# A change to a kernel

A Trainium2 kernel in Tile. Each change is traced through the code before it is run; then its result is given, and at the end why.

## The inputs

From the reference program:

~~~python
kernel_name = 'mk_adaln_ffn_d2_seqx_r4_dd6d52'
~~~

The reference program's inputs, by name, type and shape:

~~~text
x: float32 [128, 64, 1024]
cond_128: float32 [128, 128]
fside_S_0: float32 [64]
L0_cond_W0: float32 [128, 128]
L0_cond_b0: float32 [128]
L0_cond_W1: float32 [128, 128]
L0_cond_b1: float32 [128]
L0_cond_W2: float32 [128, 8]
L0_cond_b2: float32 [8]
L0_cond_weight: float32 [8, 64, 64, 1]
L0_cond_bias_k: float32 [8, 64]
L0_ffn_A: float32 [1024, 128]
L0_ffn_B: float32 [1024, 128]
L0_ffn_bias: float32 [1024]
L1_cond_weight: float32 [64, 16, 9]
L1_cond_c_weight: float32 [64, 128]
L1_ffn_W_up: float32 [1024, 1024]
L1_ffn_gate_w: float32 [4, 1024]
L1_ffn_expert_bias: float32 [4]
L1_ffn_lora_A: float32 [4, 8, 1024]
L1_ffn_lora_B: float32 [4, 1024, 8]
~~~

## The kernel

This version passes the check below.

~~~python
from contextlib import ExitStack
import numpy as np
import concourse.bass as bass
import concourse.tile as tile
from concourse import mybir
from concourse.masks import make_identity
from concourse._compat import with_exitstack
F32 = mybir.dt.float32
AF = mybir.ActivationFunctionType
ALU = mybir.AluOpType
AX = mybir.AxisListType
PSUM = bass.MemoryType.PSUM
P = 128
NB, CH, L = 128, 64, 1024
NPAIR = NB // 2
GP = 2
NG = NPAIR // GP
NC = L // P
Q = 8
GC = 16
NGC = CH // GC
BG = 2 * NGC
PAD = 4
E, R = 4, 8
ER = E * R
GL = E + ER
HC = NC // 2
H = P // 2
N = 512
GT = 64
NX = 3
NBD = 3
FIRST = 4
PLAIN = 2
PK = tuple(np.cumsum([0, P, P, 1, 1, P, 8, 8, CH, CH, E]).tolist())
@with_exitstack
def block(ctx: ExitStack, tc: tile.TileContext, a: dict, out: bass.AP):
    nc = tc.nc
    const = ctx.enter_context(tc.tile_pool(name="const", bufs=1))
    xpool = ctx.enter_context(tc.tile_pool(name="xpool", bufs=8))
    xtp = ctx.enter_context(tc.tile_pool(name="xtp", bufs=3))
    ps = ctx.enter_context(tc.tile_pool(name="ps", bufs=4, space=PSUM))
    psb = ctx.enter_context(tc.tile_pool(name="psb", bufs=1, space=PSUM))
    xbp = ctx.enter_context(tc.tile_pool(name="xbp", bufs=2))
    x1d = ctx.enter_context(tc.tile_pool(name="x1d", bufs=NX, space=bass.MemoryType.DRAM))
    bcp = ctx.enter_context(tc.tile_pool(name="bcp", bufs=3))
    z0p = ctx.enter_context(tc.tile_pool(name="z0p", bufs=2))
    cvp = ctx.enter_context(tc.tile_pool(name="cvp", bufs=1))
    ytp = ctx.enter_context(tc.tile_pool(name="ytp", bufs=2))
    sp = ctx.enter_context(tc.tile_pool(name="sp", bufs=2))
    sums = ctx.enter_context(tc.tile_pool(name="sums", bufs=1))
    tmp = ctx.enter_context(tc.tile_pool(name="tmp", bufs=1))
    dram = ctx.enter_context(tc.tile_pool(name="dram", bufs=1, space=bass.MemoryType.DRAM))
    ET = mybir.EngineType
    ctx.enter_context(tc.manual_schedule(engines={ET.PE, ET.Pool, ET.SP, ET.Activation, ET.DVE}))
    def bank(name):
        return ps.tile([P, 512], F32, tag="bank", name=name)
    def loaded(name, shape, src=None, tag=None, eng=nc.sync):
        t = const.tile(shape, F32, tag=tag or name, name=name)
        eng.dma_start(t, a[name] if src is None else src)
        return t
    ident = const.tile([P, P], F32, name="ident")
    make_identity(nc, ident)
    xs, xts, bds, aggbs, ctxs = {}, {}, {}, {}, {}
    def load_x(pr, eng=nc.gpsimd):
        xts[pr] = xtp.tile([P, NC, P], F32, tag="xt", name=f"xt{pr}")
        xs[pr] = xpool.tile([P, L], F32, tag="x", name=f"x{pr}")
        eng.dma_start(xts[pr], a["xt"][pr])
        eng.dma_start(xs[pr], a["x"][pr])
    BD = []
    for i in range(NBD):
        t = const.tile([P, GP, 2, CH], F32, name=f"bd{i}")
        nc.vector.memset(t, 0.0)
        BD.append(t)
    pk = const.tile([P, PK[-1]], F32, name="pk")
    nc.sync.dma_start(pk[:, : PK[4]], a["pk"][:, : PK[4]])
    nc.sync.dma_start(pk[:, PK[4] :], a["pk"][:, PK[4] :])
    condT, w0, b0, b1, w1, w2, b2, cwT, fs, ebias = (pk[:, f:t] for f, t in zip(PK, PK[1:]))
    warm = const.tile([P, 1], F32, name="warm")
    nc.vector.memset(warm, 0.0)
    nc.scalar.activation(warm, warm, AF.Gelu)
    bk = loaded("bias_k", [8, CH])
    bt = loaded("B", [P, NC, P])
    load_x(0, nc.sync)
    at = loaded("AT", [P, L])
    wk = loaded("wk", [P, 8, 2, CH], eng=nc.scalar)
    W, W12 = {}, []
    def load_w(name, eng):
        W[name] = const.tile([P, HC, N], F32, name=f"w{name}")
        eng.dma_start(W[name], a[f"w{name}"])
    def load_w12(eng):
        for h in range(2):
            W12.append(tmp.tile([P, HC // 2, N], F32, tag=f"tmp{h}", name=f"w12_{h}"))
            eng.dma_start(W12[h], a["w12"][:, h * HC // 2 : (h + 1) * HC // 2])
    def w_sum(name, x, y):
        W[name] = const.tile([P, HC, N], F32, name=f"w{name}")
        if "12" not in (x, y):
            nc.vector.tensor_tensor(W[name], W[x], W[y], ALU.subtract)
            return
        for h in range(2):
            part = slice(h * HC // 2, (h + 1) * HC // 2)
            u, w = (W12[h] if n == "12" else W[n][:, part] for n in (x, y))
            nc.vector.tensor_tensor(W[name][:, part], u, w, ALU.subtract)
    X = []
    for i in range(NX):
        t = cvp.tile([P, BG, P + 1], F32, tag=f"X{i}", name=f"X{i}")
        nc.gpsimd.memset(t[0 : P // 2, :, 0:1], 0.0)
        nc.gpsimd.memset(t[P // 2 : P, :, P : P + 1], 0.0)
        X.append(t)
    att = const.tile([P, 4, 32], F32, name="att")
    nc.gpsimd.memset(att, 0.0)
    ones = const.tile([P, P], F32, name="ones")
    nc.gpsimd.memset(ones, 1.0)
    rank = const.tile([P, E], F32, name="rank")
    for e in range(E):
        nc.gpsimd.memset(rank[:, e : e + 1], float(E - e))
    sel = const.tile([P, FIRST, CH, 2], F32, name="sel")
    nc.vector.tensor_copy(
        sel,
        ident[:, : 2 * FIRST].rearrange("p (t b) -> p t b", b=2).unsqueeze(2).to_broadcast([P, FIRST, CH, 2]),
    )
    fold = const.tile([P, GL], F32, name="fold")
    nc.vector.tensor_tensor(fold, ident[:, :GL], ident[:, GT : GT + GL], ALU.add)
    aggd = dram.tile([NB, CH, CH], F32, name="aggd")
    ctxd = dram.tile([NB, CH], F32, name="ctxd")
    aggbd = dram.tile([NB, CH], F32, name="aggbd")
    def load_cond(g):
        if g * GP >= FIRST:
            bds[g] = BD[g % NBD]
            for b in range(2):
                nc.sync.dma_start(
                    bds[g].rearrange("(r two) t b o -> two r t b o", two=2)[b, :, :, b, :],
                    aggd.rearrange("(t two) r o -> two r t o", two=2)[b, :, g * GP : (g + 1) * GP],
                )
            load_rows(g, aggbs, aggbd, "ab")
        load_rows(g, ctxs, ctxd, "cx")
    def load_rows(g, tiles, src, tag):
        tiles[g] = bcp.tile([P, GP, 2, CH], F32, tag=tag, name=f"{tag}{g}")
        nc.sync.dma_start(
            tiles[g].rearrange("p t b o -> p (t b o)"),
            src[2 * g * GP : 2 * (g + 1) * GP].rearrange("b o -> (b o)").unsqueeze(0).partition_broadcast(P),
        )
    def mlp(w, h, b, name):
        p = bank(f"p{name}")
        nc.tensor.matmul(p[:, :NB], w, h, start=True, stop=True)
        o = const.tile([P, NB], F32, tag=name, name=name)
        nc.scalar.activation(o, p[:, :NB], AF.Gelu, bias=b)
        return o
    def spare(j, name):
        return psb.tile([P, N], F32, tag=f"pb{j}", name=name)
    def busy(p, n):
        for _ in range(n):
            nc.tensor.matmul(p[:, :P], ident, ident, start=True, stop=True)
    def condition():
        idle = spare(0, "idle")
        busy(idle, 3)
        h = mlp(w0, condT, b0, "h0")
        busy(idle, 1)
        h = mlp(w1, h, b1, "h1")
        busy(idle, 1)
        p = bank("plogit")
        nc.tensor.matmul(p[:, :8], h, w2, start=True, stop=True)
        lg = const.tile([P, 8], F32, name="lg0")
        nc.vector.tensor_tensor(lg, p[:, :8], b2, ALU.add)
        nmx = const.tile([P, 1], F32, name="nmx")
        nc.vector.tensor_reduce(nmx, lg, AX.X, ALU.max, negate=True)
        ex = const.tile([P, 8], F32, name="ex")
        nc.scalar.activation(ex, lg, AF.Exp, bias=nmx)
        context_all()
        b_row(range(3))
        sm = const.tile([P, 1], F32, name="sm")
        nc.vector.tensor_reduce(sm, ex, AX.X, ALU.add)
        rs = const.tile([P, 1], F32, name="rs")
        nc.vector.reciprocal(rs, sm)
        nc.vector.tensor_scalar(att[:, :, :8], ex.unsqueeze(1).to_broadcast([P, 4, 8]), rs, None, ALU.mult)
    def turn_att():
        p = bank("pattT")
        nc.tensor.transpose(p[:, :P], att.rearrange("p j k -> p (j k)"), ident)
        nc.scalar.copy(attT, p[:, :P])
    def b_row(chunks):
        if 0 in chunks:
            sums_of_b.append(spare(2, "pbs8"))
        for c in chunks:
            nc.tensor.matmul(sums_of_b[0][:8, :P], ones[:, :8], bt[:, c], start=c == 0, stop=c == NC - 1)
        if NC - 1 in chunks:
            nc.scalar.copy(bs8, sums_of_b[0][:8, :P])
    def b_column():
        p = spare(3, "pbsum")
        nc.tensor.matmul(p[:, :1], bs8[:1, :], ones[:1, :1], start=True, stop=True)
        nc.scalar.copy(bsum, p[:, :1])
    attx, bdx, mv = {}, {}, {}
    def own_att(pr):
        p = bank(f"pattx{pr}")
        nc.tensor.matmul(p[:, :8], sel[:, pr].rearrange("p o b -> p (o b)"), att[:, 0, :8], start=True, stop=True)
        attx[pr] = const.tile([P, 8], F32, name=f"attx{pr}")
        nc.vector.tensor_copy(attx[pr], p[:, :8])
    def own_bias(pr):
        mv[pr] = const.tile([8, 2, CH], F32, name=f"mv{pr}")
        for b in range(2):
            nc.scalar.activation(mv[pr][:, b], bk, AF.Copy, scale=attT[:8, 2 * pr + b : 2 * pr + b + 1])
    def own_bd(pr):
        bdx[pr] = const.tile([P, 2, CH], F32, name=f"bdx{pr}")
        for k in range(8):
            w = attx[pr][:, k : k + 1]
            if k == 0:
                nc.vector.tensor_scalar(bdx[pr], wk[:, k], w, None, ALU.mult)
            else:
                nc.vector.scalar_tensor_tensor(bdx[pr], wk[:, k], w, bdx[pr], ALU.mult, ALU.add)
    bs8 = const.tile([8, P], F32, name="bs8")
    attT = const.tile([P, NB], F32, name="attT")
    bsum = const.tile([P, 1], F32, name="bsum")
    def context_all():
        p = spare(1, "pctx")
        nc.tensor.matmul(p[:, :CH], condT, cwT, start=True, stop=True)
        o = const.tile([NB, CH], F32, name="ctx")
        nc.vector.tensor_tensor(o, p[:, :CH], fs, ALU.add)
        nc.sync.dma_start(ctxd, o)
    def agg_b_all():
        p = bank("paggb")
        nc.tensor.matmul(p[:, :CH], attT[:8, :], bk, start=True, stop=True)
        o = const.tile([NB, CH], F32, name="aggb")
        nc.scalar.copy(o, p[:, :CH])
        aggs.append((aggbd, o))
    aggs = []
    def agg_all():
        first = ytp.tile([NB, 4, 512], F32, tag="yt", name="agg0")
        second = [xpool.tile([NB, 2, 512], F32, tag="x", name=f"agg1{j}") for j in range(2)]
        to = aggd.rearrange("b i o -> b (i o)").rearrange("b (j h n) -> h b j n", j=4, h=2)
        aggs.extend([(to[0], first), (to[1][:, :2], second[0]), (to[1][:, 2:], second[1])])
        for h in range(2):
            ps4 = [spare(j, f"pagg{h}_{j}") for j in range(4)]
            for j in range(4):
                rows = slice(32 * j, 32 * (j + 1))
                nc.tensor.matmul(ps4[j], attT[rows, :], wa[rows, h], start=True, stop=True)
            for j in range(4):
                to = second[j // 2][:, j % 2] if h else first[:, j]
                if j % 2:
                    nc.scalar.copy(to, ps4[j])
                else:
                    nc.vector.tensor_copy(to, ps4[j])
            yield
    def agg_out():
        for to, agg in aggs:
            nc.sync.dma_start(to, agg)
    xbs, z0s, yts, opened, sums_of_b = {}, {}, {}, {}, []
    diffs, pms, m2s, pcs = {}, {}, {}, {}
    def layer0_in(pr):
        xt = xts.pop(pr)
        pxb = bank(f"pxb{pr}")
        for c in range(NC):
            nc.tensor.matmul(pxb[:, :P], xt[:, c, :], bt[:, c, :], start=(c == 0), stop=(c == NC - 1))
        xb = xbp.tile([P, P], F32, tag="xb", name=f"xb{pr}")
        nc.scalar.copy(xb, pxb[:, :P])
        xbs[pr] = xb
    def layer0_mix(pr):
        g, t = pr // GP, pr % GP
        own = pr < FIRST
        pz = bank(f"pz{pr}")
        bd = bdx[pr] if own else bds[g][:, t]
        nc.tensor.matmul(pz[:, :P], xbs.pop(pr), bd.rearrange("p b o -> p (b o)"), start=True, stop=not own)
        z0 = z0p.tile([P, P], F32, tag="z0", name=f"z0_{pr}")
        to = z0.rearrange("k (o b) -> k b o", b=2)
        pzv = pz[:, :P].rearrange("k (b o) -> k b o", b=2)
        if own:
            nc.tensor.matmul(pz[:, :P], bs8, mv[pr].rearrange("k b o -> k (b o)"), start=False, stop=True)
            nc.scalar.copy(to, pzv)
        else:
            nc.vector.scalar_tensor_tensor(to, aggbs[g][:, t], bsum, pzv, ALU.mult, ALU.add)
        z0s[pr] = z0
    def layer0_out(pr, then=None):
        x, z0 = xs[pr], z0s.pop(pr)
        xt = X[pr % NX]
        d = x1d.tile([Q, P, P], F32, tag="x1d", name=f"x1d{pr}")
        dv = d.rearrange("q (c g) m -> (q c) g m", g=BG)
        h = P // 2
        for hf in range(2):
            cols = slice(hf * 512, (hf + 1) * 512)
            qs = slice(hf * Q // 2, (hf + 1) * Q // 2)
            pd = bank(f"pd{pr}_{hf}")
            nc.tensor.matmul(pd, z0, at[:, cols], start=True, stop=True)
            nc.vector.tensor_tensor(x[:, cols], pd, x[:, cols], ALU.add)
            nc.sync.dma_start(
                d[qs].rearrange("q r m -> r q m"), x[:, cols].rearrange("r (q m) -> r q m", m=P)
            )
        if then:
            then()
        nc.sync.dma_start(xt[h:, :, :P], dv[:h])
        nc.sync.dma_start(xt[:h, :, 1 : P + 1], dv[h:])
    def blocks(pr, b, g, first):
        skip = first // 2
        run = X[pr % NX][:, 2 * g + b, skip : skip + P]
        return run.rearrange("p (m two) -> p two m", two=2)[:, first - skip]
    def by_group(v):
        return v.rearrange("m (g q o) -> m g q o", g=NGC, q=Q)
    def context(pr, b, rows=slice(0, P)):
        v = ctxs[pr // GP][rows, pr % GP, b].rearrange("m (g o) -> m g o", g=NGC)
        return v.unsqueeze(2).to_broadcast([v.shape[0], NGC, Q, GC])
    def differences(pr):
        xt = X[pr % NX]
        diffs[pr] = tmp.tile([P, BG, 2, H], F32, tag=f"tmp{pr % 2}", name=f"df{pr}")
        at_even, at_odd, after = (
            xt[:, :, s : s + P].rearrange("p g (m two) -> p g m two", two=2)[:, :, :, i]
            for s, i in ((0, 0), (0, 1), (1, 1))
        )
        nc.gpsimd.tensor_tensor(diffs[pr][:, :, 0], at_even, at_odd, ALU.subtract)
        nc.gpsimd.tensor_tensor(diffs[pr][:, :, 1], after, at_odd, ALU.subtract)
    def shared_in(pr):
        pm = bank(f"pm{pr}")
        for g in range(NGC):
            for b in range(2):
                nc.tensor.matmul(
                    pm[b * H : (b + 1) * H, g * P : (g + 1) * P],
                    blocks(pr, b, g, 1),
                    wsum[:, g],
                    start=True,
                    stop=True,
                )
        pms[pr] = pm
    def shared_out(pr):
        pm = pms.pop(pr)
        m2 = const.tile([P, 2, 512], F32, tag=("wk", "wa")[pr % 2], name=f"m2_{pr}")
        for b in range(2):
            half = slice(b * H, (b + 1) * H)
            nc.vector.tensor_tensor(by_group(m2[half, b]), by_group(pm[half]), context(pr, b, half), ALU.add)
        for b in range(2):
            half, other = slice(b * H, (b + 1) * H), slice((1 - b) * H, (2 - b) * H)
            nc.scalar.copy(m2[other, b], m2[half, b])
        m2s[pr] = m2
    def conv_in(pr, b):
        pc = pcs[pr, b] = bank(f"pc{pr}_{b}")
        for g in range(NGC):
            cols = slice(g * P, (g + 1) * P)
            if pr < PLAIN:
                for s in range(2):
                    for o in range(2):
                        nc.tensor.matmul(
                            pc[o * H : (o + 1) * H, cols],
                            blocks(pr, b, g, o + s),
                            ws[:, g, s],
                            start=(s == 0),
                            stop=(s == 1),
                        )
            else:
                for o in range(2):
                    nc.tensor.matmul(
                        pc[o * H : (o + 1) * H, cols],
                        diffs[pr][:, 2 * g + b, o],
                        ws[:, g, o],
                        start=True,
                        stop=True,
                    )
    def conv_out(pr, b):
        if pr % 2 == 0 and b == 0:
            yts[pr // 2] = ytp.tile([P, 2, Q, P], F32, tag="yt", name=f"yt{pr // 2}")
        yt = yts[pr // 2][:, pr % 2]
        nc.vector.tensor_tensor(
            yt.rearrange("m q (o g two) -> m two g q o", two=2, g=NGC)[:, b],
            by_group(pcs.pop((pr, b))),
            context(pr, b) if pr < PLAIN else by_group(m2s[pr][:, b]),
            ALU.add,
        )
    def conv(pr):
        for b in range(2):
            conv_in(pr, b)
            conv_out(pr, b)
    def product(to, yt, w, first=True):
        for c in range(HC):
            nc.tensor.matmul(
                to, yt[:, c], w[:, c], start=first and c == 0, stop=c == HC - 1, skip_group_check=not first
            )
    def halves(d):
        yt = yts[d]
        return [[yt[:, t, h * HC : (h + 1) * HC] for h in range(2)] for t in range(2)]
    def ffn_a(d):
        opened[d] = [psb.tile([P, N], F32, tag=f"pb{i}", name=f"pb{i}_{d}") for i in range(4)]
        product(opened[d][0], halves(d)[0][0], W["11"])
        v = sums.tile([P, N], F32, tag="v", name=f"v{d}")
        nc.scalar.copy(v, opened[d][0])
        return v
    def ffn_sums(d):
        (a0, a1), (b0, b1) = halves(d)
        s = [sums.tile([P, HC, P], F32, tag=f"s{i}", name=f"s{i}_{d}") for i in range(4)]
        nc.gpsimd.tensor_tensor(s[0], b0, b1, ALU.add)
        nc.gpsimd.tensor_tensor(s[1], s[0], a0, ALU.subtract)
        nc.gpsimd.tensor_tensor(s[2], a0, b0, ALU.subtract)
        nc.gpsimd.tensor_tensor(s[3], a1, s[1], ALU.subtract)
        return s
    def gate_in(d):
        yt = yts[d]
        pg = bank(f"pg{d}")
        for c in range(NC):
            rows = slice(c % 2 * GT, (c % 2 + 1) * GT)
            nc.tensor.matmul(
                pg[rows, : 2 * P].rearrange("m (t r) -> m t r", t=2),
                gl[:, c, :],
                yt[:, :, c],
                start=c < 2,
                stop=c >= NC - 2,
            )
        zg = sp.tile([P, 2, P], F32, tag="zg", name=f"zg{d}")
        nc.scalar.copy(zg.rearrange("p t r -> p (t r)"), pg[:, : 2 * P])
        return zg
    def gate(d, zg):
        pt = bank(f"pgt{d}")
        for t in range(2):
            nc.tensor.matmul(pt[:, t * GL : (t + 1) * GL], zg[:, t], fold, start=True, stop=True)
        pv = pt[:, : 2 * GL].rearrange("p (t c) -> p t c", t=2)
        lg = sp.tile([P, 2, E], F32, tag="lg", name=f"lg{d}")
        nc.vector.tensor_tensor(lg, pv[:, :, :E], ebias.unsqueeze(1).to_broadcast([P, 2, E]), ALU.add)
        mx = sp.tile([P, 2], F32, tag="mx", name=f"mx{d}")
        nc.vector.tensor_reduce(mx, lg, AX.X, ALU.max)
        sc = sp.tile([P, 2, E], F32, tag="sc", name=f"sc{d}")
        nc.vector.tensor_tensor(sc, lg, mx.unsqueeze(2).to_broadcast([P, 2, E]), ALU.is_equal)
        nc.vector.tensor_tensor(sc, sc, rank.unsqueeze(1).to_broadcast([P, 2, E]), ALU.mult)
        ms = sp.tile([P, 2], F32, tag="ms", name=f"ms{d}")
        nc.vector.tensor_reduce(ms, sc, AX.X, ALU.max)
        oh = sp.tile([P, 2, E], F32, tag="oh", name=f"oh{d}")
        nc.vector.tensor_tensor(oh, sc, ms.unsqueeze(2).to_broadcast([P, 2, E]), ALU.is_equal)
        zm = sp.tile([P, 2, 2, E, R], F32, tag="zm", name=f"zm{d}")
        for h in range(2):
            nc.vector.tensor_tensor(
                zm[:, :, h],
                pv[:, :, E:].rearrange("p t (e r) -> p t e r", e=E),
                oh.unsqueeze(3).to_broadcast([P, 2, E, R]),
                ALU.mult,
            )
        return zm
    def turn(d, zm):
        p = bank(f"pzt{d}")
        nc.tensor.transpose(p[:, :P], zm.rearrange("p t h e r -> p (t h e r)"), ident)
        zt = sp.tile([P, P], F32, tag="zt", name=f"zt{d}")
        nc.scalar.copy(zt, p[:, :P])
        return zt
    def ffn(d, v, s):
        (a0, a1), (b0, b1) = halves(d)
        p = opened.pop(d)
        xa, xb = xs.pop(2 * d), xs.pop(2 * d + 1)
        lo, hi = slice(0, N), slice(N, L)
        if d:
            product(p[0], a1, W["21"], False)
        zg = gate_in(d)
        if 2 * d + 2 < NPAIR:
            shared_in(2 * d + 2)
            shared_out(2 * d + 2)
        product(p[1], s[1], W["T2"])
        u2 = sums.tile([P, N], F32, tag="u2", name=f"u2_{d}")
        nc.vector.tensor_tensor(u2, p[1], v, ALU.add)
        zm = gate(d, zg)
        product(p[2], s[2], W["T3"])
        u3 = sums.tile([P, N], F32, tag="u3", name=f"u3_{d}")
        nc.vector.tensor_tensor(u3, p[2], u2, ALU.add)
        nc.gpsimd.tensor_tensor(xa[:, hi], xa[:, hi], u2, ALU.add)
        nc.gpsimd.tensor_tensor(xb[:, lo], xb[:, lo], u2, ALU.add)
        nc.gpsimd.tensor_tensor(xb[:, hi], xb[:, hi], u3, ALU.add)
        product(p[3], s[0], W["T1"])
        zt = turn(d, zm)
        nc.vector.tensor_tensor(xb[:, hi], p[3], xb[:, hi], ALU.add)
        product(p[2], b1, W["-T4"], False)
        product(p[3], s[3], W["22"], False)
        del yts[d]
        last = bank(f"pl{d}")
        for j, to in enumerate((p[0], p[3], p[2], last)):
            rows = slice(j * ER, (j + 1) * ER)
            nc.tensor.matmul(to, zt[rows, :], lb[rows, :], start=j == 3, stop=True, skip_group_check=j < 3)
        for x, cols, part in ((xa, lo, p[0]), (xa, hi, p[3]), (xb, lo, p[2]), (xb, hi, last)):
            nc.vector.tensor_tensor(x[:, cols], part, x[:, cols], ALU.add)
            if part is p[3]:
                nc.sync.dma_start(out[2 * d], xa)
        nc.sync.dma_start(out[2 * d + 1], xb)
    def add_fbias(pr, eng):
        eng.tensor_tensor(xs[pr], xs[pr], fbias, ALU.add)
    def layer0(pr):
        layer0_in(pr)
        layer0_mix(pr)
        layer0_out(pr)
    def between(d, A, B, a, b):
        ahead = A < NPAIR
        conv_in(a, 0)
        conv_in(a, 1)
        shared_in(b)
        conv_out(a, 0)
        conv_out(a, 1)
        if ahead:
            layer0_in(A)
        shared_out(b)
        if ahead:
            layer0_in(B)
            layer0_mix(A)
        conv_in(b, 0)
        conv_in(b, 1)
        conv_out(b, 0)
        conv_out(b, 1)
        if ahead:
            layer0_out(A)
            layer0_mix(B)
        v = ffn_a(d)
        if ahead:
            layer0_out(B)
        return v
    condition()
    fbias = loaded("ffn_bias", [P, L], a["ffn_bias"].unsqueeze(0).partition_broadcast(P), eng=nc.scalar)
    xts[1] = xtp.tile([P, NC, P], F32, tag="xt", name="xt1")
    nc.scalar.dma_start(xts[1], a["xt"][1])
    wa = loaded("wa", [P, 2, 512], eng=nc.scalar)
    xs[1] = xpool.tile([P, L], F32, tag="x", name="x1")
    nc.scalar.dma_start(xs[1], a["x"][1])
    ws = loaded("ws", [P, NGC, 2, P], eng=nc.scalar)
    own_att(0)
    own_att(1)
    turn_att()
    b_row(range(3, NC))
    own_bias(0)
    layer0_in(0)
    own_bd(0)
    add_fbias(0, nc.vector)
    layer0_mix(0)
    b_column()
    agg_b_all()
    layer0_out(0, lambda: load_x(2, nc.sync))
    own_bd(1)
    add_fbias(1, nc.vector)
    own_bias(1)
    load_cond(0)
    load_w("11", nc.sync)
    add_fbias(2, nc.gpsimd)
    layer0_in(1)
    agg = agg_all()
    next(agg)
    layer0_mix(1)
    own_att(2)
    def rest():
        load_w("21", nc.sync)
        load_cond(1)
    layer0_out(1, rest)
    load_w12(nc.sync)
    load_w("22", nc.sync)
    load_x(3, nc.sync)
    gl = loaded("gl", [P, NC, GT])
    lb = loaded("lb", [P, N])
    add_fbias(3, nc.gpsimd)
    next(agg)
    own_bd(2)
    own_bias(2)
    conv(0)
    own_att(3)
    own_bd(3)
    own_bias(3)
    layer0(2)
    v = ffn_a(0)
    w_sum("T1", "12", "11")
    conv(1)
    w_sum("T2", "22", "T1")
    load_x(4)
    load_x(5)
    product(opened[0][0], halves(0)[0][1], W["21"], False)
    layer0(3)
    w_sum("T3", "22", "12")
    w_sum("-T4", "21", "T2")
    agg_out()
    wsum = const.tile([P, NGC, P], F32, tag="sel", name="wsum")
    nc.gpsimd.tensor_tensor(wsum, ws[:, :, 0], ws[:, :, 1], ALU.add)
    for d in range(NPAIR // 2):
        pairs = [pr for pr in (2 * d + 4, 2 * d + 5) if pr < NPAIR]
        more = 2 * d + 2 < NPAIR
        s = ffn_sums(d)
        if more:
            differences(2 * d + 2)
        if pairs:
            load_cond(d + 2)
        for pr in pairs:
            add_fbias(pr, nc.gpsimd)
        if more:
            differences(2 * d + 3)
        ffn(d, v, s)
        for pr in (2 * d + 6, 2 * d + 7):
            if pr < NPAIR:
                load_x(pr)
        if more:
            v = between(d + 1, 2 * d + 4, 2 * d + 5, 2 * d + 2, 2 * d + 3)
def _by_rows(v):
    v = v.reshape(2, NGC, GC, *v.shape[2:])
    return np.moveaxis(v, (2, 1, 0), (0, 1, 2)).reshape(P, *v.shape[3:])
def _by_channel(w, axis):
    return np.take(w, np.arange(CH).reshape(NGC, GC).T.ravel(), axis)
def _phased(w):
    return w.reshape(*w.shape[:-1], P, Q).swapaxes(-1, -2).reshape(w.shape)
def _rows(w):
    n = w.shape[0]
    return _phased(w).T.reshape(Q, P, n).transpose(1, 0, 2)
def _even_first(w):
    return np.concatenate([w[0::2], w[1::2]])
def _taps(w):
    ws = np.zeros((Q, GC, NGC, 2, Q, GC), w.dtype)
    for g in range(NGC):
        own = w[g * GC : (g + 1) * GC]
        for s in range(2):
            for p in range(Q):
                for q in range(Q):
                    k = Q * s + p - q
                    if 0 <= k < w.shape[2]:
                        ws[p, :, g, s, q, :] = own[:, :, k].T
    return ws.reshape(P, NGC, 2, P)
def kernel(**inputs):
    import concourse.bacc as bacc
    from concourse.bass_utils import run_bass_kernel_spmd
    i = {k: np.asarray(v) for k, v in inputs.items()}
    x = _phased(np.stack([_by_rows(i["x"][2 * t : 2 * t + 2]) for t in range(NPAIR)]))
    w = _by_channel(_by_channel(i["L0_cond_weight"][..., 0], 1), 2).transpose(2, 0, 1)[..., None]
    wup = _even_first(_phased(_rows(i["L1_ffn_W_up"])))
    lora_b = _phased(i["L1_ffn_lora_B"].transpose(0, 2, 1).reshape(ER, L))
    lora_a = i["L1_ffn_lora_A"].reshape(ER, L)
    arrays = {
        "x": x,
        "xt": x.reshape(NPAIR, P, NC, P).transpose(0, 3, 2, 1),
        "pk": np.concatenate(
            [
                i["cond_128"].T,
                i["L0_cond_W0"],
                i["L0_cond_b0"][:, None],
                i["L0_cond_b1"][:, None],
                i["L0_cond_W1"],
                i["L0_cond_W2"],
                np.tile(i["L0_cond_b2"], (P, 1)),
                i["L1_cond_c_weight"].T,
                np.tile(i["fside_S_0"], (P, 1)),
                np.tile(i["L1_ffn_expert_bias"], (P, 1)),
            ],
            1,
        ),
        "wk": np.stack(
            [np.pad(w, ((0, 0),) * 3 + ((b, 1 - b),)) for b in range(2)], 1
        ).reshape(P, 8, CH, 2).swapaxes(2, 3),
        "wa": np.pad(
            w[..., 0].swapaxes(0, 1).reshape(8, 4, 1024).swapaxes(0, 1), ((0, 0), (0, 24), (0, 0))
        ).reshape(P, 2, 512),
        "bias_k": _by_channel(i["L0_cond_bias_k"], 1),
        "AT": _phased(i["L0_ffn_A"].T),
        "B": _rows(i["L0_ffn_B"].T),
        "ffn_bias": _phased(i["L0_ffn_bias"]),
        "ws": _taps(i["L1_cond_weight"]),
        "gl": np.pad(
            _even_first(_rows(np.concatenate([i["L1_ffn_gate_w"], lora_a]))), ((0, 0), (0, 0), (0, GT - GL))
        ),
        **{
            f"w{h + 1}{k + 1}": wup[:, h * HC : (h + 1) * HC, k * N : (k + 1) * N]
            for h in range(2)
            for k in range(2)
        },
        "lb": np.concatenate([lora_b[:, :N], lora_b[:, N:]] * 2),
    }
    arrays = {k: np.ascontiguousarray(v) for k, v in arrays.items()}
    nc = bacc.Bacc("TRN2", target_bir_lowering=False, num_devices=1)
    aps = {
        k: nc.dram_tensor(f"in_{k}", v.shape, mybir.dt.from_np(v.dtype), kind="ExternalInput").ap()
        for k, v in arrays.items()
    }
    out = nc.dram_tensor("out", (NPAIR, P, L), F32, kind="ExternalOutput").ap()
    with tile.TileContext(nc) as tc:
        block(tc, aps, out)
    r = run_bass_kernel_spmd(nc, [{f"in_{k}": v for k, v in arrays.items()}], core_ids=[0])
    got = r.results[0]["out"].reshape(NPAIR, GC, NGC, 2, Q, P)
    return np.ascontiguousarray(got.transpose(0, 3, 2, 1, 5, 4)).reshape(NB, CH, L)
~~~

## The check

Each version is built for the chip and then run in the instruction-level simulator with its race detector on. The run must end, and the outputs must be finite and agree with the reference within bounds. A version can fail by a data race, a semaphore race, a deadlock, NaN or inf, wrong values, a read of memory that it has not written, or a refusal by the build. The simulator fills memory that was never written with NaN and refuses most reads of bytes that still belong to an earlier tile. Tile gives a tile its slot at its first write; tiles of one tag take their slots in the order in which the code first writes them, while other ready work may be reordered; a deadlock over slots is found when the kernel is built.

## Change 1, to the kernel above

~~~diff
--- before.py
+++ after.py
@@ -167,7 +167,6 @@
         ex = const.tile([P, 8], F32, name="ex")
         nc.scalar.activation(ex, lg, AF.Exp, bias=nmx)
         context_all()
-        b_row(range(3))
         sm = const.tile([P, 1], F32, name="sm")
         nc.vector.tensor_reduce(sm, ex, AX.X, ALU.add)
         rs = const.tile([P, 1], F32, name="rs")
@@ -177,13 +176,11 @@
         p = bank("pattT")
         nc.tensor.transpose(p[:, :P], att.rearrange("p j k -> p (j k)"), ident)
         nc.scalar.copy(attT, p[:, :P])
-    def b_row(chunks):
-        if 0 in chunks:
-            sums_of_b.append(spare(2, "pbs8"))
-        for c in chunks:
-            nc.tensor.matmul(sums_of_b[0][:8, :P], ones[:, :8], bt[:, c], start=c == 0, stop=c == NC - 1)
-        if NC - 1 in chunks:
-            nc.scalar.copy(bs8, sums_of_b[0][:8, :P])
+    def b_row():
+        p = spare(2, "pbs8")
+        for c in range(NC):
+            nc.tensor.matmul(p[:8, :P], ones[:, :8], bt[:, c], start=c == 0, stop=c == NC - 1)
+        nc.scalar.copy(bs8, p[:8, :P])
     def b_column():
         p = spare(3, "pbsum")
         nc.tensor.matmul(p[:, :1], bs8[:1, :], ones[:1, :1], start=True, stop=True)
@@ -242,7 +239,7 @@
     def agg_out():
         for to, agg in aggs:
             nc.sync.dma_start(to, agg)
-    xbs, z0s, yts, opened, sums_of_b = {}, {}, {}, {}, []
+    xbs, z0s, yts, opened = {}, {}, {}, {}
     diffs, pms, m2s, pcs = {}, {}, {}, {}
     def layer0_in(pr):
         xt = xts.pop(pr)
@@ -431,7 +428,7 @@
         zt = sp.tile([P, P], F32, tag="zt", name=f"zt{d}")
         nc.scalar.copy(zt, p[:, :P])
         return zt
-    def ffn(d, v, s):
+    def ffn(d, v, s, then=None):
         (a0, a1), (b0, b1) = halves(d)
         p = opened.pop(d)
         xa, xb = xs.pop(2 * d), xs.pop(2 * d + 1)
@@ -442,6 +439,8 @@
         if 2 * d + 2 < NPAIR:
             shared_in(2 * d + 2)
             shared_out(2 * d + 2)
+        if then:
+            then()
         product(p[1], s[1], W["T2"])
         u2 = sums.tile([P, N], F32, tag="u2", name=f"u2_{d}")
         nc.vector.tensor_tensor(u2, p[1], v, ALU.add)
@@ -505,60 +504,62 @@
     xs[1] = xpool.tile([P, L], F32, tag="x", name="x1")
     nc.scalar.dma_start(xs[1], a["x"][1])
     ws = loaded("ws", [P, NGC, 2, P], eng=nc.scalar)
+    load_x(2, nc.sync)
     own_att(0)
     own_att(1)
     turn_att()
-    b_row(range(3, NC))
     own_bias(0)
     layer0_in(0)
+    b_row()
     own_bd(0)
     add_fbias(0, nc.vector)
+    own_bd(1)
     layer0_mix(0)
+    load_w("11", nc.scalar)
     b_column()
     agg_b_all()
-    layer0_out(0, lambda: load_x(2, nc.sync))
-    own_bd(1)
-    add_fbias(1, nc.vector)
     own_bias(1)
     load_cond(0)
-    load_w("11", nc.sync)
+    layer0_out(0)
+    load_w12(nc.sync)
+    add_fbias(1, nc.vector)
     add_fbias(2, nc.gpsimd)
     layer0_in(1)
     agg = agg_all()
     next(agg)
     layer0_mix(1)
     own_att(2)
-    def rest():
-        load_w("21", nc.sync)
-        load_cond(1)
-    layer0_out(1, rest)
-    load_w12(nc.sync)
-    load_w("22", nc.sync)
+    own_att(3)
+    load_cond(1)
+    layer0_out(1, lambda: load_w("22", nc.sync))
+    load_w("21", nc.sync)
     load_x(3, nc.sync)
     gl = loaded("gl", [P, NC, GT])
     lb = loaded("lb", [P, N])
     add_fbias(3, nc.gpsimd)
+    wsum = const.tile([P, NGC, P], F32, tag="sel", name="wsum")
+    nc.gpsimd.tensor_tensor(wsum, ws[:, :, 0], ws[:, :, 1], ALU.add)
     next(agg)
     own_bd(2)
     own_bias(2)
+    layer0_in(2)
     conv(0)
-    own_att(3)
+    layer0_mix(2)
+    layer0_out(2)
+    w_sum("T1", "12", "11")
     own_bd(3)
     own_bias(3)
-    layer0(2)
     v = ffn_a(0)
-    w_sum("T1", "12", "11")
     conv(1)
-    w_sum("T2", "22", "T1")
     load_x(4)
     load_x(5)
+    layer0_in(3)
+    w_sum("T2", "22", "T1")
+    w_sum("T3", "22", "12")
     product(opened[0][0], halves(0)[0][1], W["21"], False)
-    layer0(3)
-    w_sum("T3", "22", "12")
+    layer0_mix(3)
     w_sum("-T4", "21", "T2")
     agg_out()
-    wsum = const.tile([P, NGC, P], F32, tag="sel", name="wsum")
-    nc.gpsimd.tensor_tensor(wsum, ws[:, :, 0], ws[:, :, 1], ALU.add)
     for d in range(NPAIR // 2):
         pairs = [pr for pr in (2 * d + 4, 2 * d + 5) if pr < NPAIR]
         more = 2 * d + 2 < NPAIR
@@ -569,9 +570,9 @@
             load_cond(d + 2)
         for pr in pairs:
             add_fbias(pr, nc.gpsimd)
+        ffn(d, v, s, None if d else lambda: layer0_out(3))
         if more:
             differences(2 * d + 3)
-        ffn(d, v, s)
         for pr in (2 * d + 6, 2 * d + 7):
             if pr < NPAIR:
                 load_x(pr)
~~~

### Trace

1. Hunks in order.
 - `condition`: `b_row(range(3))` goes.
 - `b_row` loses its chunks and uses a local `p = spare(2, "pbs8")` (tag pb2); `sums_of_b` goes.
 - `ffn` gains `then`, called after `shared_out(2d+2)` and before the matmuls into `p[1]`.
 - Prelude: `load_x(2, nc.sync)` earlier (tags xt, x); whole `b_row()` after `layer0_in(0)`; `own_bd(1)`, `own_bias(1)`, `load_cond(0)`, `load_cond(1)`, `own_att(3)` earlier; weight loads reordered, `w11` onto the scalar queue.
 - `wsum` (tag sel) moves before the second `next(agg)`; layers 0 of pairs 2 and 3 are split into in, mix and out; the `w_sum` calls move.
 - Loop: `layer0_out(3)` runs inside `ffn(0)`; `differences(2d+3)` runs after `ffn(d)`.

2. Names. `sums_of_b` had uses only in the old `b_row`; both calls with a range are removed and the single call is `b_row()`. `None if d else lambda: layer0_out(3)` parses as a conditional whose else arm is the lambda, so only d=0 passes a callable. `layer0_out` still takes `then=None`. Nothing dangling.

3. `bs8`. Who writes it before the first read? `b_row()` accumulates c=0..7 into `p[:8, :P]` with start at 0 and stop at 7, then `nc.scalar.copy(bs8, p[:8, :P])`. The first reader is `nc.tensor.matmul(pz[:, :P], bs8, mv[pr]...)` in `layer0_mix(0)`, written after it; `b_column` is later still. `ones` and `bt` are written earlier in the prelude. The accumulation group has bank pb2 to itself, so the zero-region clearing described by the Trainium skill's PSUM page touches no other open group. pb2 is next taken by `pagg0_2`, after the copy. Closed.

4. Operands of `layer0_mix` for pairs 0 to 3.
 - Pair 0: `own_att(0)`, `own_bias(0)`, `own_bd(0)`, `layer0_in(0)` all precede it.
 - Pair 1: `own_bd(1)` and `own_bias(1)` precede `layer0_mix(1)`, and `turn_att()` precedes both `own_bias` calls.
 - Pair 2: `own_bd(2)`, `own_bias(2)`, `layer0_in(2)` precede `layer0_mix(2)`.
 - Pair 3: `own_att(3)`, then `own_bd(3)`, `own_bias(3)`, `layer0_in(3)`, then `layer0_mix(3)`.
 The bias adds: `add_fbias(1, nc.vector)` precedes `layer0_out(1)`, and `add_fbias(2)`, `add_fbias(3)` precede theirs. Every key exists when popped or indexed.

5. Tag xt, 3 slots. First writes are xt0, xt1, xt2, xt3, xt4, xt5. Does early xt2 block? Three slots hold xt0 to xt2 at once. xt3 on sync waits for `layer0_in(0)`, written before. xt4 waits for `layer0_in(1)`, xt5 for `layer0_in(2)`; both precede `load_x(4)` and `load_x(5)`. xt6 comes after `ffn(0)`, and `layer0_in(3)` has run by then. None of these waits points forward.

6. Tag x, 8 slots: x0, x1, x2, x3, agg10, agg11, x4, x5 fill exactly eight. x6 and x7 follow `agg_out()` and the output stores of pair 0 and 1, so slots return. Tag yt, 2 slots: agg0, yt0, then yt1 first written in `between(1, ...)`, after `agg_out()`.

7. Tag sel, one slot: does `wsum` displace `sel` too early? The last read of `sel` is the matmul in `own_att(3)`, now directly after `own_att(2)` and before `wsum`. Pool waits on that matmul, which needs `sel`, `att`, a bank and its turn behind the PE instructions written before it. `wsum` is 4×128 floats, `sel` 4×64×2: equal size. Its other input `ws` is loaded on the scalar queue earlier. Closed by the moved `own_att(3)`.

8. Tags wk and wa. `m2_2` takes wk at `shared_out(2)` in `ffn(0)`; the last read of `wk` is `own_bd(3)`, before the loop. `m2_3` takes wa in `between`; `agg_all` is finished. Closed.

9. Weights. T1 = w12−w11 needs `W12` and `W["11"]`, both loaded; T2 = w22−T1 follows T1; T3 = w22−w12; −T4 = w21−T2 follows T2. `W["21"]` is loaded before `product(opened[0][0], ..., W["21"], False)`. tmp0 and tmp1 carry `w12_0` and `w12_1`; T3 is the last reader, ahead of `differences(2)` and `differences(3)`. The arithmetic is unchanged.

10. `layer0_out(3)` in `ffn(0)`. It fills `X[0]`; the last readers of the old contents are the matmuls of `conv(0)`, written earlier. Who reads the new contents? `differences(3)` and `shared_in(3)`. `differences(3)` is now after `ffn(0)`, thus after the writes; had it stayed above, it would have read pair 0's data. `shared_in(2)` in the same `ffn` reads `X[2]`, filled by `layer0_out(2)` in the prelude. `differences(2)` also reads `X[2]`. DRAM tile x1d3 is written after the readback of x1d0, which preceded `conv(0)`.

11. Can the insertion deadlock on banks? PE order in `ffn(0)`: pg0, pm2, pd3_0, pd3_1, then p[1], pgt0. Four bank slots. pg0 is drained by the scalar copy to `zg`; pm2 by DVE in `shared_out(2)`; pd3 halves by DVE adds to `x`. None of these waits on a later PE instruction: cx1 for `shared_out(2)` comes from `load_cond(1)` in the prelude. `z0_3` sits in one of two z0 slots; the next, z0_4, is written in `between`, later. `opened[0][0]` in pb0 stays untouched by the pd banks. Closed.

12. Pool at d=0: `ffn_sums(0)`, `differences(2)`, bias adds for 4 and 5, the u2 and u3 adds, `differences(3)`, loads of 6 and 7. `differences(3)` waits on sync readbacks that depend on DVE and PE work earlier in `ffn(0)`; the only consumer, `conv_in(3, ...)`, is in `between`. For d=1, diffs 5 in tmp1 needs `conv_in(3, ...)` done, in the preceding `between`. In a middle trip, `differences(2d+3)` reads what `layer0_out(B)` wrote in the previous `between`, and `X[2d+3]` is next overwritten by pair 2d+6, one `between` beyond. At d=31 `more` is false. Closed.

13. Rows of contexts. `load_cond(0)` and `load_cond(1)` have g·GP = 0 and 2, below FIRST, so they read only `ctxd`, stored by `context_all()` in `condition`. `load_cond(2)` is the first to read `aggd`, after `agg_out()`. Three cx slots hold cx0 to cx2; cx3 follows the uses of cx0.

14. Weighing. No new operand shape or engine choice breaks a rule: Pool touches only SBUF, and the scalar queue starts an ordinary load of `w11`. The riskiest access is the read of `X[0]` by `differences(3)`, closed by moving that call below `ffn(d, v, s, ...)`; second is the slot of `sel`, closed by `own_att(3)` before `wsum`. The forecast is a pass.

Verdict before the run: it passes the check (chance of passing: 92 in 100).

### Result

The version passed the check. It also gave the right result on a Trainium2 chip.

## Why change 1 passed

A near version produced NaN or inf:

~~~text
NonfiniteError: aggd_151 has 8192 nan elements, 100%
~~~

From that version to this one:

~~~diff
--- before.py
+++ after.py
@@ -560,7 +560,5 @@
     layer0_mix(3)
     w_sum("-T4", "21", "T2")
-    def fourth():
-        layer0_out(3)
-        agg_out()
+    agg_out()
     for d in range(NPAIR // 2):
         pairs = [pr for pr in (2 * d + 4, 2 * d + 5) if pr < NPAIR]
@@ -573,5 +571,5 @@
         for pr in pairs:
             add_fbias(pr, nc.gpsimd)
-        ffn(d, v, s, None if d else fourth)
+        ffn(d, v, s, None if d else lambda: layer0_out(3))
         if more:
             differences(2 * d + 3)
~~~

The riskiest place is the order of `agg_out()` and the first `load_cond` that reads `aggd`. `load_cond(g)` reads `aggd` and `aggbd` only when `g * GP >= FIRST`; with `GP = 2` and `FIRST = 4` the first such call is `load_cond(2)`. The loop makes it at d=0 through `load_cond(d + 2)`, before `ffn(d, v, s, ...)`. Here `agg_out()` stands before the loop, so its stores precede that read in the code, and the read depends on them.

The near version kept `agg_out()` inside `fourth`, run by `ffn(0)` as `then`, after `load_cond(2)`. That read then had no earlier writer to depend on. The message says `aggd_151 has 8192 nan elements, 100%`. One `load_cond` DMA takes, for one b, 64 r × 2 t × 64 o = 8192 elements, so its whole source was NaN, the simulator's fill for unwritten memory. The message names the tensor but not the instruction; the count fits one `load_cond` DMA, and in that version only `load_cond(2)` reads `aggd` before `agg_out()`.

The rule, from the code and the checker's stated fill, is that a dependency on a tile follows writes already in the code. Moving only `layer0_out(3)` into `ffn(0)` is safe: `differences(3)` now follows that call. The near version on a chip is not run.

The trace in hindsight. The forecast was right. Step 13 decided it: "`load_cond(2)` is the first to read `aggd`, after `agg_out()`" is the order whose loss gave the near version its NaN. Step 14 ranks the `X[0]` read and the `sel` slot first and leaves this one out, though step 13 had closed it. The pass, in simulator and on chip, settles the slot and bank orders of steps 5 to 11 for this schedule.

To carry over. When work moves into a callback run inside a later call, compare each DRAM write it carries with the first read of that tensor in code order, here `agg_out()` with `load_cond(2)`, before checking slots.
